# A change to a kernel

A Trainium2 kernel in raw Bass. Each change is traced through the code before it is run; then its result is given, and at the end why.

## The inputs

From the reference program:

~~~python
kernel_name = 'mk_gnn_preln_d2_gnn_r8_3df9b3'
~~~

The reference program's inputs, by name, type and shape:

~~~text
x: float32 [6250, 128]
src: int32 [106250]
dst: int32 [106250]
edge_attr_128: float32 [106250, 128]
L0_gnn_W_l1: float32 [128, 128]
L0_gnn_b_l1: float32 [128]
L0_gnn_W_r1: float32 [128, 128]
L0_gnn_W_l2: float32 [128, 128]
L0_gnn_b_l2: float32 [128]
L0_gnn_W_r2: float32 [128, 128]
L0_gnn_W_l3: float32 [128, 128]
L0_gnn_b_l3: float32 [128]
L0_gnn_W_r3: float32 [128, 128]
L1_gnn_mw1: float32 [256, 128]
L1_gnn_mb1: float32 [128]
L1_gnn_uw1: float32 [256, 128]
L1_gnn_ub1: float32 [128]
L1_gnn_uw2: float32 [128, 128]
L1_gnn_ub2: float32 [128]
~~~

## The kernel

This version passes the check below. Parts that the changes do not touch are left out, as marked.

~~~python
from contextlib import ExitStack
import concourse.bass as bass
from concourse import mybir
F32 = mybir.dt.float32
BF16 = mybir.dt.bfloat16
F16 = mybir.dt.float16
I32 = mybir.dt.int32
U32 = mybir.dt.uint32
ALU = mybir.AluOpType
ACT = mybir.ActivationFunctionType
AX_X = mybir.AxisListType.X
P = 128
N = 6250
D = 128
E = 106250
EPS = 1e-5
NTILE = -(-N // P)
NP = NTILE * P
JC = 4
CH = JC * P
NCH = -(-NTILE // JC)
JL = NTILE - (NCH - 1) * JC
BT = 3
W = 31
NT = -(-E // (P * BT)) * BT
NB = NT // BT
EP = NT * P
PAD_DST = 8191
HOTS = 4
HALF = 2 * BT
NHALF = -(-NT // HALF)
CW = 10
GT = 12
G = 100
RG = 5
NR = 9
R0 = 7
NG = NR * RG
NC = NG * GT
SPLIT = R0 * RG * GT
KW = NTILE * CW
KEYS = KW + NTILE
KS = KEYS + KEYS % 2
LB = 6
NPAIR = 4
NBANK = 3
FAR = 1.0e6
PIECE = [10, 10, 10, 10, 9]
NPIECE = len(PIECE)
RING = 2
DB = 4
DEGREE_AT = [12, 26, 40]
ADD_AT = [2, 4, 6, 8, 10]
NA = NP + G
assert sum(PIECE) == NTILE and KW <= 512 and RG * G <= 512 and NC * P <= E and GT % BT == 0 and GT % LB == 0
assert len(DEGREE_AT) * DB == GT and len(ADD_AT) == RG and ADD_AT[-1] < DEGREE_AT[0] and PAD_DST >= NP + W
ROUNDS = [R0, NR, NR, 0]
ROUNDS_BEFORE = [sum(ROUNDS[:l]) for l in range(4)]
FIRST = [r * RG * GT // BT for r in ROUNDS]
BLOCKS = [NB - f for f in FIRST]
BLOCKS_BEFORE = [sum(BLOCKS[:l]) for l in range(5)]
STEPS = [r * NTILE for r in ROUNDS]
LEAD, STEP_NUM, STEP_DEN = 90, 2, 5
BLOCK_FROM, BLOCK_NUM, BLOCK_DEN, BLOCK_TAIL = 13, 22, 5, 4
def steps_done(l, i):
    if l > 0:
        return i + 1
    counting = max(0, min(i, NC - 1) - LEAD + 1) * STEP_NUM // STEP_DEN
    return min(STEPS[0], counting + max(0, i - NC + 1))
def block_tick(l, n):
    if l > 0:
        return (n + 2) * STEPS[l] // (BLOCKS[l] + 1) - 1
    i = BLOCK_FROM + n * BLOCK_NUM // BLOCK_DEN
    in_count = (NC - BLOCK_FROM) * BLOCK_DEN // BLOCK_NUM
    return i if n < in_count else NC + BLOCK_TAIL * (n - in_count + 1)
TICKS = [NC + STEPS[0] - steps_done(0, NC - 1), STEPS[1], STEPS[2], 0]
assert all(block_tick(l, BLOCKS[l] - 1) < TICKS[l] and steps_done(l, TICKS[l] - 1) == STEPS[l] for l in range(3))
def ticks(l):
    n = 0
    for i in range(TICKS[l]):
        n0 = n
        while n < BLOCKS[l] and block_tick(l, n) <= i:
            n += 1
        yield i, range(n0, n), range(steps_done(l, i - 1) if i else 0, steps_done(l, i))
LAPS = 6
def slot(l, n):
    g = BLOCKS_BEFORE[l] + n
    return g % LAPS, g // LAPS
def after(eng, sem, value):
    if value > 0:
        eng.wait_ge(sem, value)
def staggered(*stages):
    for at in range(NCH + max(lag for lag, _ in stages)):
        for lag, stage in stages:
            if 0 <= at - lag < NCH:
                c = at - lag
                stage(c, c % 2, JC if c < NCH - 1 else JL)
def gnn_kernel(nc, x, src_t, dst_t, dst_first, tile_first, edge_T, WlT, bl, WrT, mw1, mb1, uw1, ub1, uw2, ub2, out):
    with ExitStack() as ctx:
        def sb(name, shape, dt=F32):
            return ctx.enter_context(nc.sbuf_tensor(name, shape, dt))
        def sem(name):
            return ctx.enter_context(nc.semaphore(name))
        bank = [ctx.enter_context(nc.psum_tensor(f"bank{b}", [P, 512], F32)) for b in range(8)]
        table = [nc.dram_tensor(f"table{l}", [NP, D], F32).ap() for l in range(4)]
        counts = nc.dram_tensor("counts", [NG, P, NTILE * G], F16).ap()
        ident = sb("ident", [P, P])
        ones = sb("ones", [P, P])
        ones_h = sb("ones_h", [P, P], BF16)
# ... lines 110 to 135 left out
        onehot = sb("onehot", [P, HOTS, BT, W])
        onehot_h = onehot[:, :, :, :].rearrange("p k t w -> p (k t w)").bitcast(BF16).rearrange(
            "p (k t w h) -> p k t w h", k=HOTS, t=BT, h=2)
        PIECES, PAIRS, LOWS, DEGS = RING * RG * PIECE[0] * G, NPAIR * KS, 2 * LB * P, DB * RG * G
        region = sb("region", [P, PIECES + PAIRS + LOWS + DEGS], BF16)
        ring = region[:, 0:PIECES].bitcast(F16).rearrange("p (q b n) -> p q b n", q=RING, b=RG)
        pairhot = region[:, PIECES:PIECES + PAIRS].rearrange("p (k n) -> p k n", k=NPAIR)
        lowhot = region[:, PIECES + PAIRS:PIECES + PAIRS + LOWS].rearrange("p (k j n) -> p k j n", k=2, j=LB)
        degree_hot = region[:, PIECES + PAIRS + LOWS:].rearrange("p (j b n) -> p j b n", j=DB, b=RG)
        EF, PRE = 2 * HALF * P, 2 * BT * D
        efT = region[:, 0:2 * EF].bitcast(F32).rearrange("p (q n) -> p q n", q=2)
        pre = region[:, 2 * EF:2 * EF + 2 * PRE].bitcast(F32).rearrange("p (q n) -> p q n", q=2)
        msg = region[:, 2 * EF + 2 * PRE:2 * EF + 4 * PRE].bitcast(F32).rearrange("p (q t d) -> p q t d", q=2, t=BT)
        scratch = region[:, :].bitcast(I32)
        wides = [KS, NT, NT, NC, NC, NC + 2, NC, NC, NC, NC, NT, NT]
        iota_i, dst_i, first_i, src_high, src_low, start_i, own_i, carry_i, offset_i, valid_i, outside_i, real_i = (
            scratch[:, sum(wides[:n]):sum(wides[:n + 1])] for n in range(len(wides)))
        start_f, own, carry, offset, valid, outside, real = (
            a.bitcast(F32) for a in (start_i, own_i, carry_i, offset_i, valid_i, outside_i, real_i))
        rest_rows = gath[:, 0:2 * JC, :].rearrange("p (q j) d -> p q j d", q=2)
        dense_sum = sb("dense_sum", [P, RG * G])
        SHARED = 2 * NTILE * G
# ... lines 158 to 173 left out
        const_built = sem("const_built")
        prep = sem("prep")
        PREP_PLACES, PREP_LEFT = 8, 40
        prep_act = sem("prep_act")
        left_sum = sem("left_sum")
        flag_ready = sem("flag_ready")
        gathered = [sem(f"gathered{s}") for s in range(LAPS * BT)]
        onehot_ready = sem("onehot_ready")
        block_summed = sem("block_summed")
        added = sem("added")
        lowhot_ready = sem("lowhot_ready")
        pairhot_ready = sem("pairhot_ready")
        starts_ready = sem("starts_ready")
# ... lines 187 to 190 left out
        counts_in = [sem(f"counts_in{q}") for q in range(RING)]
        piece_used = sem("piece_used")
        degree_hot_ready = sem("degree_hot_ready")
        degree_hot_used = sem("degree_hot_used")
        round_drained = sem("round_drained")
        dense_added = sem("dense_added")
        ef_in = [sem("ef_in0"), sem("ef_in1")]
        edge_mm = sem("edge_mm")
        pre_ready = sem("pre_ready")
        msg_ready = sem("msg_ready")
        acc_zeroed = sem("acc_zeroed")
        degree_zeroed = sem("degree_zeroed")
        out_written = [sem("out_written0"), sem("out_written1")]
# ... lines 204 to 206 left out
        LN = ["stats_ready", "var_ready", "std_ready", "rstd_ready", "y_ready", "hn_ready", "turned", "hT_ready"]
        CONV = ["agg_ready", "z_mm", "z_ready", "turned", "rows_ready", "res_ready"]
        PARTS = ["part0_ready", "part1_ready", "rest_ready", "parts_ready"]
        USED = [LN + PARTS, CONV + PARTS, CONV + PARTS, LN + ["agg_ready", "z_mm", "z_ready", "x1_ready", "hn_turned", "row_mm", "rows_ready", "h_added", "ub2_added"],
                ["z_mm", "z_ready", "row_mm", "rows_ready"]]
        USED[1] = USED[1] + ["sums_done", "degree_ready", "inverse_ready"]
        st = [{n: sem(f"n{k}_{n}") for n in names} for k, names in enumerate(USED)]
        LEFT = ["idx", "gathered", "onehot", "summed", "added"]
        lf = [{n: sem(f"left{l}_{n}") for n in LEFT + (["ef_in", "edge_mm", "pre", "msg"] if l == 3 else [])} for l in range(4)]
        def apart(eng):
            eng.sem_inc(passed, 1)
        def cols(c, n):
            return slice(c * CH, c * CH + n * P)
        def node_rows(t, c, n):
            return t[cols(c, n), :].rearrange("(j p) d -> p j d", p=P)
        def by_tile(b, n):
            return bank[b][:, 0:n * P].rearrange("p (j d) -> p j d", j=n)
        def kept(c, n):
            return acc[:, 1, cols(c, n)].rearrange("p (j d) -> p j d", j=n)
        def kept_rows(c, q, n):
            return kept(c, n)
        def hn_rows(c, q, n):
            return hn[:, q, 0:n]
        def rows_rows(c, q, n):
            return rows[:, q, 0:n]
        def count_bank(t):
            return bank[2 + t % NBANK][:, 0:KW].rearrange("p (h w) -> p h w", h=NTILE)
        def sum_bank(ordinal):
            return bank[6 - ordinal % 2][:, 0:RG * G]
        def piece_slot(l, r, p):
            x = NPIECE * (ROUNDS_BEFORE[l] + r) + p
            return x, x % RING
        block = ctx.enter_context(nc.Block())
        @block.sync
        def _(sp):
            sp.dma_start(dst_i, dst_t).then_inc(edges_in, 16)
# ... lines 243 to 256 left out
            def write_table(l, s, ready, of):
                def stage(c, q, n):
                    sp.wait_ge(s[ready], c + 1)
                    sp.dma_start(node_rows(table[l], c, n), of(c, q, n)).then_inc(table_in[l][q], 16)
                return stage
            staggered((0, write_table(0, st[0], "hn_ready", kept_rows)))
            def load_piece(l, r, p):
                at, w = sum(PIECE[:p]), PIECE[p]
                x, q = piece_slot(l, r, p)
                after(sp, piece_used, x - RING + 1)
                sp.dma_start(ring[:, q, :, 0:w * G],
                             counts[bass.ds(RG * r, RG), :, at * G:(at + w) * G].rearrange("b p n -> p b n")
                             ).then_inc(counts_in[q], 16)
            def load_edges(h):
                w = min(HALF, NT - h * HALF) * P
                after(sp, edge_mm, 2 * (h - 1))
                sp.dma_start(efT[:, h % 2, 0:w], edge_T[:, bass.ds(h * HALF * P, w)]).then_inc(ef_in[h % 2], 16)
            for l in range(4):
                if l < 3:
                    for r in range(ROUNDS[l]):
                        for p in range(NPIECE):
                            if l == 0 and p == 0:
                                groups = RG * (r + 1)
                                for k in range(2):
                                    sp.wait_ge(counts_out[k], 16 * ((groups + 1 - k) // 2))
                            if not (l > 0 and r == 0 and p < RING):
                                load_piece(l, r, p)
                    if l == 0:
                        for k in range(2):
                            sp.wait_ge(counts_out[k], 16 * ((NG + 1 - k) // 2))
                else:
                    for h in range(2, NHALF):
                        load_edges(h)
                sp.wait_ge(flag_ready, 1)
                n_left = sp.value_load(left_flag[0:1, 0:1], min_val=0, max_val=EP)
                with sp.If(n_left > 0):
                    s = lf[l]
                    with sp.Fori(0, NT) as t:
                        sp.wait_ge(s["added"], NCH * t + 1)
                        apart(sp)
                        sp.dma_start(idx_left[:, :], src_t[:, bass.ds(t, 1)],
                                     allow_slow_non_contiguous=True).then_inc(s["idx"], 16)
                        if l == 3:
                            sp.dma_start(ef_left, edge_T[:, bass.ds(t * P, P)]).then_inc(s["ef_in"], 16)
                    sp.wait_ge(s["added"], NCH * NT + 1)
                if l < 2:
                    for p in range(RING):
                        load_piece(l + 1, 0, p)
                elif l == 2:
                    sp.wait_ge(piece_used, NPIECE * ROUNDS_BEFORE[3])
                    for h in range(2):
                        load_edges(h)
                if l < 2:
                    staggered((0, write_table(l + 1, st[l + 1], "rows_ready", rows_rows)))
                elif l == 2:
                    def load_x(c, q, n):
                        after(sp, st[3]["x1_ready"], c - 1)
                        sp.dma_start(xin[:, q, 0:n], node_rows(x, c, n)).then_inc(x_in[q], 16)
                    staggered((9, write_table(3, st[3], "rows_ready", rows_rows)), (0, load_x))
            def write_out(c, q, n):
                sp.wait_ge(st[4]["rows_ready"], c + 1)
                sp.dma_start(node_rows(out, c, n), rows[:, q, 0:n]).then_inc(out_written[q], 16)
            staggered((0, write_out))
# ... lines 320 to 322 left out
        def _(pool):
# ... lines 324 to 332 left out
            def first_rest(s, of, to):
                def stage(c, q, n):
                    pool.wait_ge(s["part0_ready"], c + 1)
                    after(pool, s["parts_ready"], c - 1)
                    after(pool, s["part1_ready"], c - 1)
                    nc.gpsimd.tensor_tensor(to[:, q, 0:n], of(c, q, n), parts[:, 0, c * JC:c * JC + n, :], ALU.subtract).then_inc(s["rest_ready"], 1)
                return stage
            def third_part(s, of):
                def stage(c, q, n):
                    pool.wait_ge(s["part1_ready"], c + 1)
                    nc.gpsimd.tensor_tensor(parts[:, 2, c * JC:c * JC + n, :], of[:, q, 0:n], parts[:, 1, c * JC:c * JC + n, :],
                                            ALU.subtract).then_inc(s["parts_ready"], 1)
                return stage
            def zero(s):
                def stage(c, q, n):
                    pool.wait_ge(s["z_mm"], c + 1)
                    end = NA if c == NCH - 1 else (c + 1) * CH
                    nc.gpsimd.memset(acc[:, 0, c * CH:end], 0.0).then_inc(acc_zeroed, 1)
                return stage
            def add_h(c, q, n):
                pool.wait_ge(st[3]["hn_ready"], c + 1)
                nc.gpsimd.tensor_tensor(kept(c, n), kept(c, n), hn[:, q, 0:n], ALU.add).then_inc(st[3]["h_added"], 1)
            def add_ub2(c, q, n):
                pool.wait_ge(st[3]["h_added"], c + 1)
                nc.gpsimd.tensor_tensor(kept(c, n), kept(c, n), ub2_all[:, :, :].to_broadcast([P, n, D]), ALU.add).then_inc(st[3]["ub2_added"], 1)
            def at_least_one(c, q, n):
                if c == 0:
                    pool.wait_ge(st[1]["sums_done"], 1)
                to = acc[:, 1, cols(c, n)]
                nc.gpsimd.tensor_scalar(to, to, 1.0, None, ALU.max).then_inc(st[1]["degree_ready"], 1)
            pool.wait_ge(edges_in, 64)
            nc.gpsimd.memset(shared[:, :].bitcast(F32), 0.0).then_inc(starts_ready, 1)
            for l in range(4):
# ... lines 366 to 376 left out
                for n in range(BLOCKS[l]):
# ... lines 378 to 382 left out
                    apart(pool)
                    for j in range(BT):
                        t = BT * (FIRST[l] + n) + j
                        pool.indirect_dma_start(
                            out=gath[:, BT * place + j, :], out_offset=None, in_=table[l],
                            in_offset=bass.IndirectOffsetOnAxis(ap=src_sb[:, t:t + 1].bitcast(U32), axis=0),
                        ).then_inc(gathered[BT * place + j], 16)
                pool.wait_ge(flag_ready, 1)
                n_left = pool.value_load(left_flag[0:1, 0:1], min_val=0, max_val=EP)
                with pool.If(n_left > 0):
                    s = lf[l]
                    with pool.Fori(0, NT) as t:
                        pool.wait_ge(s["idx"], 16 * t + 16)
                        apart(pool)
                        pool.indirect_dma_start(
                            out=gath_left, out_offset=None, in_=table[l],
                            in_offset=bass.IndirectOffsetOnAxis(ap=idx_left[:, 0:1].bitcast(U32), axis=0),
                        ).then_inc(s["gathered"], 16)
        @block.scalar
        def _(act):
            act.wait_ge(const_built, 5)
            nc.scalar.copy(iota_h[:, :], iota_i).then_inc(prep_act, 1)
            def deviation(s):
                def stage(c, q, n):
                    act.wait_ge(s["var_ready"], c + 1)
                    nc.scalar.activation(std[:, q, 0:n], meanvar[:, q, 0:n, 1], ACT.Sqrt, bias=eps_col[:, 0:1]).then_inc(s["std_ready"], 1)
                return stage
            def positive(c, q, n):
                act.wait_ge(st[0]["y_ready"], c + 1)
                nc.scalar.activation(kept(c, n), kept(c, n), ACT.Relu).then_inc(st[0]["hn_ready"], 1)
            def features(s, turned, b):
                def stage(c, q, n):
                    act.wait_ge(s[turned], c + 1)
                    nc.scalar.copy(hT[:, cols(c, n)], bank[b + q][:, 0:n * P]).then_inc(s["hT_ready"], 1)
                return stage
            def second_part(s, of):
                def stage(c, q, n):
                    act.wait_ge(s["rest_ready"], c + 1)
                    nc.scalar.copy(parts[:, 1, c * JC:c * JC + n, :], of[:, q, 0:n]).then_inc(s["part1_ready"], 1)
                return stage
            def first_part(c, q, n):
                act.wait_ge(st[0]["hn_ready"], c + 1)
                nc.scalar.copy(parts[:, 0, c * JC:c * JC + n, :], kept(c, n)).then_inc(st[0]["part0_ready"], 1)
# ... lines 426 to 428 left out
            for l in range(4):
                if l == 0:
                    act.wait_ge(prep, PREP_PLACES)
                    act.wait_ge(starts_ready, 1)
                    for t in range(NC):
# ... lines 434 to 438 left out
                        after(act, counts_ready, t)
                        nc.scalar.copy(stage[:, g % 2, :, bass.ds(at, CW)], count_bank(t)).then_inc(counts_ready, 1)
                        if t % GT == GT - 1:
                            act.wait_ge(counts_ready, t + 1)
                            act.dma_start(counts[g], stage[:, g % 2].rearrange("p h w -> p (h w)")).then_inc(counts_out[g % 2], 16)
                elif l == 3:
                    for n in range(NB):
                        act.wait_ge(pre_ready, n + 1)
                        after(act, block_summed, BLOCKS_BEFORE[3] + n - 1)
                        nc.scalar.activation(msg[:, n % 2], pre[:, n % 2].rearrange("p (t d) -> p t d", t=BT),
                                             ACT.Silu).then_inc(msg_ready, 1)
                if l == 3:
                    act.wait_ge(flag_ready, 1)
                    n_left = act.value_load(left_flag[0:1, 0:1], min_val=0, max_val=EP)
                    with act.If(n_left > 0):
                        s = lf[3]
                        with act.Fori(0, NT) as t:
                            act.wait_ge(s["pre"], t + 1)
                            nc.scalar.activation(msg_left, pre_left, ACT.Silu).then_inc(s["msg"], 1)
                elif l < 2:
                    s = st[l + 1]
                    def convolved(c, q, n):
                        act.wait_ge(s["z_mm"], c + 1)
                        to = hT[:, cols(c, n)] if l == 0 else z[:, q, 0:n * P]
                        if l == 1:
                            after(act, s["res_ready"], c - 1)
                        nc.scalar.activation(to, bank[q][:, 0:n * P], ACT.Relu, bias=bcol[:, l:l + 1]).then_inc(s["z_ready"], 1)
                    def by_rows(c, q, n):
                        act.wait_ge(s["turned"], c + 1)
                        after(act, table_in[l + 1][q], 16 * (c // 2))
                        after(act, s["rest_ready"], c - 1)
                        nc.scalar.copy(rows[:, q, 0:n], by_tile(2 + q, n)).then_inc(s["rows_ready"], 1)
                        nc.scalar.copy(parts[:, 0, c * JC:c * JC + n, :], by_tile(2 + q, n)).then_inc(s["part0_ready"], 1)
                    staggered((4, second_part(s, hn)), (2, by_rows), (0, convolved))
                else:
                    s = st[3]
                    def convolved(c, q, n):
                        act.wait_ge(s["z_mm"], c + 1)
                        after(act, s["turned"], c - 1)
                        nc.scalar.activation(z[:, q, 0:n * P], bank[q][:, 0:n * P], ACT.Identity, bias=bcol[:, 2:3]).then_inc(s["z_ready"], 1)
                    def normalised(c, q, n):
                        act.wait_ge(s["y_ready"], c + 1)
                        after(act, s["hn_turned"], c - 1)
                        after(act, s["h_added"], c - 1)
                        for j in range(n):
                            m = nc.scalar.activation(hn[:, q, j, :], kept(c, n)[:, j, :], ACT.Relu, scale=rstd[:, q, j:j + 1], bias=shift[:, q, j:j + 1])
                        m.then_inc(s["hn_ready"], 1)
                    staggered((7, features(s, "hn_turned", 4)), (5, normalised), (4, deviation(s)), (0, convolved))
            s = st[4]
            def updated(c, q, n):
                act.wait_ge(s["z_mm"], c + 1)
                after(act, s["row_mm"], c - 1)
                nc.scalar.activation(z[:, q, 0:n * P], bank[q][:, 0:n * P], ACT.Silu, bias=bcol[:, 3:4]).then_inc(s["z_ready"], 1)
            staggered((0, updated))
        @block.tensor
        def _(pe):
            pe.wait_ge(const_built, 5)
            def turn_rows(s, of, turned, b):
                def stage(c, q, n):
                    pe.wait_ge(s["hn_ready"], c + 1)
                    after(pe, s["hT_ready"], c - 1)
                    for j in range(n):
                        m = nc.tensor.transpose(bank[b + q][:, j * P:(j + 1) * P], of(c, q, n)[:, j, :], ident[:, :])
                    m.then_inc(s[turned], 1)
                return stage
            staggered((0, turn_rows(st[0], kept_rows, "turned", 2)))
            pe.wait_ge(st[0]["hT_ready"], NCH)
            pe.wait_ge(prep, PREP_LEFT)
            nc.tensor.matmul(bank[7][:, 0:1], ones[:, :], left_n[:, :], start=True, stop=True).then_inc(left_sum, 1)
            pe.wait_ge(consts_in, 16 * 11)
            pe.wait_ge(flag_ready, 1)
            def sum_block(l, n, rows_of):
                done = BLOCKS_BEFORE[l] + n
                place, fills = slot(l, n)
                pe.wait_ge(onehot_ready, done + 1)
                after(pe, added, done - 1)
                for j in range(BT):
                    t = BT * place + j
                    if l < 3:
                        pe.wait_ge(gathered[t], 16 * fills + 16)
                    mm = nc.tensor.matmul(bank[n % 2][:, 0:W], rows_of(t, j), onehot[:, n % HOTS, j, :], start=(j == 0), stop=(j == BT - 1))
                if l == 0:
                    for j in range(BT):
                        mm = nc.tensor.matmul(bank[n % 2][:, W:2 * W], ones_h[:, :], onehot_h[:, n % HOTS, j, :, 1], start=(j == 0), stop=(j == BT - 1))
                mm.then_inc(block_summed, 1)
            def low_of(t):
                return lowhot[:, t // LB % 2, t % LB, :]
            def count_tile(t):
                if t % LB == 0:
                    pe.wait_ge(lowhot_ready, t // LB + 1)
                pe.wait_ge(pairhot_ready, t + 1)
                after(pe, counts_ready, t - NBANK + 1)
                mm = nc.tensor.matmul(count_bank(t), low_of(t), pairhot[:, t % NPAIR, 0:KW].rearrange("p (h w) -> p h w", h=NTILE),
                                      start=True, stop=(t == 0))
                if t > 0:
                    mm = nc.tensor.matmul(count_bank(t)[:, :, 0:1], low_of(t - 1),
                                          pairhot[:, (t - 1) % NPAIR, KW:KEYS].rearrange("p (h o) -> p h o", o=1), start=False, stop=True)
                mm.then_inc(tile_counted, 1)
            def dense_step(l, d):
                r, hi = d // NTILE, d % NTILE
                ordinal = ROUNDS_BEFORE[l] + r
                p = hi // PIECE[0]
                h = hi % PIECE[0]
                x, q = piece_slot(l, r, p)
                if h == 0:
                    pe.wait_ge(counts_in[q], 16 * (x // RING + 1))
                if hi == 0:
                    after(pe, round_drained, ordinal - 1)
                if hi % JC == 0 and r == 0:
                    pe.wait_ge(st[l]["parts_ready"], hi // JC + 1)
                for a in range(3):
                    mm = nc.tensor.matmul(sum_bank(ordinal).rearrange("p (b n) -> p b n", b=RG), parts[:, a, hi, :],
                                          ring[:, q, :, h * G:(h + 1) * G],
                                          start=(hi == 0 and a == 0), stop=(hi == NTILE - 1 and a == 2))
                if h == PIECE[p] - 1:
                    mm.then_inc(piece_used, 1)
                if l == 0 and hi in DEGREE_AT:
                    b = DEGREE_AT.index(hi)
                    pe.wait_ge(degree_hot_ready, len(DEGREE_AT) * r + b + 1)
                    if b == 0:
                        after(pe, dense_added, RG * r)
                    for j in range(DB):
                        mm = nc.tensor.matmul(bank[7][:, 0:RG * G], ones_h[:, :], degree_hot[:, j].rearrange("p b n -> p (b n)"),
                                              start=(b == 0 and j == 0), stop=(b == len(DEGREE_AT) - 1 and j == DB - 1))
                    mm.then_inc(degree_hot_used, 1)
            def edge_products(n):
                h = n // 2
                if n % 2 == 0:
                    pe.wait_ge(ef_in[h % 2], 16 * (h // 2) + 16)
                after(pe, pre_ready, n - 1)
                for j in range(BT):
                    t = (n % 2) * BT + j
                    mm = nc.tensor.matmul(bank[4 + n % 2][:, j * D:(j + 1) * D], efT[:, h % 2, t * P:(t + 1) * P],
                                          mw[:, 1, :], start=True, stop=True)
                mm.then_inc(edge_mm, 1)
            for l in range(4):
                for i, blocks, steps in ticks(l):
                    if l == 0 and i < NC:
                        count_tile(i)
                    for n in blocks:
                        sum_block(l, n, lambda t, j: gath[:, t, :])
                    for d in steps:
                        dense_step(l, d)
                if l == 3:
                    edge_products(0)
                    for n in range(NB):
                        if n + 1 < NB:
                            edge_products(n + 1)
                        pe.wait_ge(msg_ready, n + 1)
                        sum_block(3, n, lambda t, j, n=n: msg[:, n % 2, j, :])
                n_left = pe.value_load(left_flag[0:1, 0:1], min_val=0, max_val=EP)
                with pe.If(n_left > 0):
                    s = lf[l]
                    with pe.Fori(0, NT) as t:
                        if l == 3:
                            pe.wait_ge(s["ef_in"], 16 * t + 16)
                            nc.tensor.matmul(bank[5][:, 0:D], ef_left, mw[:, 1, :], start=True, stop=True).then_inc(s["edge_mm"], 1)
                            pe.wait_ge(s["msg"], t + 1)
                        else:
                            pe.wait_ge(s["gathered"], 16 * t + 16)
                        for c in range(NCH):
                            w = min(CH, NP - c * CH)
                            pe.wait_ge(s["onehot"], NCH * t + c + 1)
                            mm = nc.tensor.matmul(bank[4][:, 0:w], gath_left if l < 3 else msg_left, hot_left[:, 0:w],
                                                  start=True, stop=True)
                            if l == 0:
                                mm = nc.tensor.matmul(bank[5][:, 0:w], ones[:, :], hot_left[:, 0:w], start=True, stop=True)
                            mm.then_inc(s["summed"], 1)
                    pe.wait_ge(s["added"], NCH * NT + 1)
                if l == 3:
                    break
                s = st[l + 1]
                def convolve(c, q, n):
                    pe.wait_ge(s["agg_ready"], c + 1)
                    after(pe, s["z_ready"], c - 1)
                    nc.tensor.matmul(bank[q][:, 0:n * P], wl[:, l, :], acc[:, 0, cols(c, n)], start=True, stop=False)
                    nc.tensor.matmul(bank[q][:, 0:n * P], wr[:, l, :], hT[:, cols(c, n)], start=False, stop=True).then_inc(s["z_mm"], 1)
                def turn_features(c, q, n):
                    pe.wait_ge(s["res_ready"] if l == 1 else s["z_ready"], c + 1)
                    after(pe, s["part0_ready"] if l < 2 else s["x1_ready"], c - 1)
                    for j in range(n):
                        of = z[:, q, j * P:(j + 1) * P] if l == 2 else hT[:, c * CH + j * P:c * CH + (j + 1) * P]
                        mm = nc.tensor.transpose(bank[2 + q][:, j * P:(j + 1) * P], of, ident[:, :])
                    mm.then_inc(s["turned"], 1)
                def message_rows(c, q, n):
                    pe.wait_ge(s["hT_ready"], c + 1)
                    after(pe, s["rows_ready"], c - 1)
                    for j in range(n):
                        to = bank[6 + q][:, j * P:(j + 1) * P]
                        mm = nc.tensor.matmul(to, hT[:, c * CH + j * P:c * CH + (j + 1) * P], mw[:, 0, :], start=True, stop=True)
                    mm.then_inc(s["row_mm"], 1)
                if l < 2:
                    staggered((2, turn_features), (0, convolve))
# ... lines 632 to 634 left out
            s = st[4]
            pe.wait_ge(added, BLOCKS_BEFORE[4])
            def update(c, q, n):
                after(pe, s["z_ready"], c - 1)
                nc.tensor.matmul(bank[q][:, 0:n * P], uw[:, 0, :], hT[:, cols(c, n)], start=True, stop=False)
                nc.tensor.matmul(bank[q][:, 0:n * P], uw[:, 1, :], acc[:, 0, cols(c, n)], start=False, stop=True).then_inc(s["z_mm"], 1)
            def update_rows(c, q, n):
                pe.wait_ge(s["z_ready"], c + 1)
                after(pe, s["rows_ready"], c - 1)
                for j in range(n):
                    to = bank[2 + q][:, j * P:(j + 1) * P]
                    mm = nc.tensor.matmul(to, z[:, q, j * P:(j + 1) * P], uw2_sb[:, :], start=True, stop=True)
                mm.then_inc(s["row_mm"], 1)
            staggered((2, update_rows), (0, update))
        @block.vector
        def _(dve):
# ... lines 651 to 653 left out
                def stage(c, q, n):
                    before(c, q, n)
                    of = kept(c, n)
                    for j in range(n):
                        m = nc.vector.bn_stats(stats[:, q, j, :], of[:, j, :])
                    m.then_inc(s["stats_ready"], 1)
                    dve.wait_ge(s["stats_ready"], c + 1)
                    after(dve, s["std_ready"], c - 1)
                    for j in range(n):
                        m = nc.vector.bn_aggr(meanvar[:, q, j, :], stats[:, q, j, :])
                    m.then_inc(s["var_ready"], 1)
                return stage
            def normalise(c, q, n):
                s = st[0]
                dve.wait_ge(s["std_ready"], c + 1)
                nc.vector.reciprocal(rstd[:, q, 0:n], std[:, q, 0:n]).then_inc(s["rstd_ready"], 1)
                dve.wait_ge(s["rstd_ready"], c + 1)
                for j in range(n):
                    to = kept(c, n)[:, j, :]
                    m = nc.vector.tensor_scalar(to, to, meanvar[:, q, j, 0:1], rstd[:, q, j:j + 1], ALU.subtract, ALU.mult)
                m.then_inc(s["y_ready"], 1)
            def x_loaded(c, q, n):
                dve.wait_ge(x_chunk_in[c], 16)
            def first_rest(s, of, to):
                def stage(c, q, n):
                    dve.wait_ge(s["part0_ready"], c + 1)
                    after(dve, s["parts_ready"], c - 1)
                    after(dve, s["part1_ready"], c - 1)
                    nc.vector.tensor_tensor(to[:, q, 0:n], of(c, q, n), parts[:, 0, c * JC:c * JC + n, :], ALU.subtract).then_inc(s["rest_ready"], 1)
                return stage
# ... lines 684 to 697 left out
            def step(ins):
                steps[0] += 1
                ins.then_inc(prep, 1)
                dve.wait_ge(prep, steps[0])
# ... lines 702 to 757 left out
            for l in range(4):
                R = 2 if l == 0 else 1
                def hot(n):
                    after(dve, block_summed, BLOCKS_BEFORE[l] + n - HOTS + 1)
                    b = rel[:, bass.ds(FIRST[l] + n, 1), :].rearrange("p o t -> p t o").to_broadcast([P, BT, W])
                    nc.vector.tensor_tensor(onehot[:, n % HOTS], iota_w, b, ALU.is_equal).then_inc(onehot_ready, 1)
                def add(n):
                    if n == 0:
                        dve.wait_ge(acc_zeroed, NCH * (l + 1))
                    done = BLOCKS_BEFORE[l] + n
                    w0 = dve.value_load(first_row[0:1, bass.ds(FIRST[l] + n, 1)], min_val=0, max_val=N - 1)
                    dve.wait_ge(block_summed, done + 1)
                    after(dve, added, done)
                    to = acc[:, 0:R, bass.ds(w0, W)]
                    nc.vector.tensor_tensor(to, to, bank[n % 2][:, 0:R * W].rearrange("p (r w) -> p r w", r=R), ALU.add).then_inc(added, 1)
                def drain_round(r):
                    ordinal = ROUNDS_BEFORE[l] + r
                    dve.wait_ge(piece_used, NPIECE * (ordinal + 1))
                    after(dve, dense_added, RG * ordinal)
                    for b in range(RG):
                        m = nc.vector.scalar_tensor_tensor(out=dense_sum[:, b * G:(b + 1) * G], in0=iota_f[:, 0:G],
                                                           scalar=width[:, RG * r + b:RG * r + b + 1], in1=sum_bank(ordinal)[:, b * G:(b + 1) * G],
                                                           op0=ALU.is_lt, op1=ALU.mult)
                    m.then_inc(round_drained, 1)
# ... lines 782 to 795 left out
                def low_hot(b):
                    if b > 1:
                        dve.wait_ge(tile_counted, LB * (b - 1) + 1)
                    of = low[:, b * LB:(b + 1) * LB].rearrange("p (j o) -> p j o", o=1).to_broadcast([P, LB, P])
                    among = iota_h[:, 0:P].rearrange("p (o n) -> p o n", o=1).to_broadcast([P, LB, P])
                    nc.vector.tensor_tensor(lowhot[:, b % 2], among, of, ALU.is_equal).then_inc(lowhot_ready, 1)
                def pair_hot(t):
                    after(dve, tile_counted, t - NPAIR + 2)
                    nc.vector.tensor_scalar(pairhot[:, t % NPAIR, :], iota_h[:, :], key[:, t:t + 1], None, ALU.is_equal).then_inc(pairhot_ready, 1)
                def hot_degree(r, b):
                    after(dve, degree_hot_used, len(DEGREE_AT) * r + b)
                    among = iota_f[:, 0:G].rearrange("p (o n) -> p o n", o=1).to_broadcast([P, RG, G])
                    for j in range(DB):
                        of = group_rel[:, RG * r:RG * (r + 1), b * DB + j:b * DB + j + 1].to_broadcast([P, RG, G])
                        m = nc.vector.tensor_tensor(degree_hot[:, j], among, of, ALU.is_equal)
                    m.then_inc(degree_hot_ready, 1)
# ... lines 812 to 823 left out
                    dve.wait_ge(st[0]["rest_ready"], NCH)
                    nc.vector.memset(acc[:, 1, :], 0.0).then_inc(degree_zeroed, 1)
                    dve.wait_ge(degree_zeroed, 1)
                def add_features(n):
                    dve.wait_ge(edge_mm, n + 1)
                    place, fills = slot(3, n)
                    for j in range(BT):
                        dve.wait_ge(gathered[BT * place + j], 16 * fills + 16)
                    after(dve, msg_ready, n - 1)
                    nc.vector.tensor_tensor(pre[:, n % 2], bank[4 + n % 2][:, 0:BT * D],
                                            gath[:, BT * place:BT * (place + 1), :].rearrange("p t d -> p (t d)"), ALU.add).then_inc(pre_ready, 1)
                summed = 0
                for i, blocks, steps in ticks(l):
                    if l == 0 and i < NC:
                        if i % LB == 0 and 0 < i < NC - LB:
                            low_hot(i // LB + 1)
# ... lines 840 to 862 left out
                    for k in range(2):
                        dve.wait_ge(counts_out[k], 16 * ((NG + 1 - k) // 2))
                if l == 3:
                    for n in range(NB):
                        hot(n)
                        add_features(n)
                        if n:
                            add(n - 1)
                    add(NB - 1)
                n_left = dve.value_load(left_flag[0:1, 0:1], min_val=0, max_val=EP)
                dve.wait_ge(added, BLOCKS_BEFORE[l + 1])
                with dve.If(n_left > 0):
                    s = lf[l]
                    nc.vector.memset(hot_left, 0.0).then_inc(s["added"], 1)
                    with dve.Fori(0, NT) as t:
                        if l == 3:
                            dve.wait_ge(s["edge_mm"], t + 1)
                            dve.wait_ge(s["gathered"], 16 * t + 16)
                            nc.vector.tensor_tensor(pre_left, bank[5][:, 0:D], gath_left, ALU.add).then_inc(s["pre"], 1)
                        for c in range(NCH):
                            w = min(CH, NP - c * CH)
                            dve.wait_ge(s["added"], NCH * t + c + 1)
                            nc.vector.tensor_scalar(hot_left, iota_f[:, :], float(CH * c), left[:, bass.ds(t, 1)],
                                                    ALU.add, ALU.is_equal).then_inc(s["onehot"], 1)
                            dve.wait_ge(s["summed"], NCH * t + c + 1)
                            to = acc[:, 0, c * CH:c * CH + w]
                            m = nc.vector.tensor_tensor(to, to, bank[4][:, 0:w], ALU.add)
                            if l == 0:
                                to = acc[:, 1, c * CH:c * CH + w]
                                m = nc.vector.tensor_tensor(to, to, bank[5][:, 0:w], ALU.add)
                            m.then_inc(s["added"], 1)
                    dve.wait_ge(s["added"], NCH * NT + 1)
                if l == 3:
                    break
# ... lines 897 to 899 left out
                def inverse(c, q, n):
                    dve.wait_ge(s["degree_ready"], c + 1)
                    to = acc[:, 1, cols(c, n)]
                    nc.vector.reciprocal(to, to).then_inc(s["inverse_ready"], 1)
                def average(c, q, n):
                    if l == 0:
                        dve.wait_ge(s["inverse_ready"], c + 1)
                    to = acc[:, 0, cols(c, n)]
                    nc.vector.tensor_tensor(to, to, acc[:, 1, cols(c, n)], ALU.mult).then_inc(s["agg_ready"], 1)
                def add_input(c, q, n):
                    dve.wait_ge(s["z_ready"], c + 1)
                    to = hT[:, cols(c, n)]
                    nc.vector.tensor_tensor(to, z[:, q, 0:n * P], to, ALU.add).then_inc(s["res_ready"], 1)
                def residual(c, q, n):
                    dve.wait_ge(s["turned"], c + 1)
                    dve.wait_ge(x_in[q], 16 * (c // 2) + 16)
                    nc.vector.tensor_tensor(kept(c, n), xin[:, q, 0:n], by_tile(2 + q, n), ALU.add).then_inc(s["x1_ready"], 1)
                    dve.wait_ge(s["x1_ready"], c + 1)
                def scale_and_shift(c, q, n):
                    dve.wait_ge(s["std_ready"], c + 1)
                    after(dve, s["hn_ready"], c - 1)
                    nc.vector.reciprocal(rstd[:, q, 0:n], std[:, q, 0:n]).then_inc(s["rstd_ready"], 1)
                    dve.wait_ge(s["rstd_ready"], c + 1)
                    nc.vector.scalar_tensor_tensor(out=shift[:, q, 0:n], in0=meanvar[:, q, 0:n, 0], scalar=-1.0, in1=rstd[:, q, 0:n],
                                                   op0=ALU.mult, op1=ALU.mult).then_inc(s["y_ready"], 1)
                def with_bias(c, q, n):
                    dve.wait_ge(s["row_mm"], c + 1)
                    after(dve, table_in[3][q], 16 * (c // 2))
                    nc.vector.tensor_tensor(rows[:, q, 0:n], by_tile(6 + q, n), mb1_all[:, :, :].to_broadcast([P, n, D]),
                                            ALU.add).then_inc(s["rows_ready"], 1)
                if l == 0:
                    staggered((1, average), (0, inverse))
# ... lines 932 to 936 left out
            def result(c, q, n):
                dve.wait_ge(s["row_mm"], c + 1)
                dve.wait_ge(st[3]["ub2_added"], c + 1)
                after(dve, out_written[q], 16 * (c // 2))
                nc.vector.tensor_tensor(rows[:, q, 0:n], by_tile(2 + q, n), kept(c, n), ALU.add).then_inc(s["rows_ready"], 1)
            staggered((0, result))
def kernel(**inputs):
# ... lines 944 to 949 left out
    edge_T = np.zeros((D, EP), a["edge_attr_128"].dtype)
# ... lines 951 to 967 left out
    args = [nc.dram_tensor(f"in_{n}", v.shape, mybir.dt.from_np(v.dtype), kind="ExternalInput").ap() for n, v in arrays.items()]
    out = nc.dram_tensor("out", (NP, D), F32, kind="ExternalOutput").ap()
# ... lines 970 to 973 left out
~~~

## The check

Each version is built for the chip and then run in the instruction-level simulator with its race detector on. The run must end, and the outputs must be finite and agree with the reference within bounds. A version can fail by a data race, a semaphore race, a deadlock, NaN or inf, wrong values, a read of memory that it has not written, or a refusal by the build. The simulator fills memory that was never written with NaN and refuses most reads of bytes that still belong to an earlier tile.

## Change 1, to the kernel above

~~~diff
--- before.py
+++ after.py
@@ -26,7 +26,13 @@
 NB = NT // BT
 EP = NT * P
 PAD_DST = 8191
-HOTS = 4
+HOTS = 6
+SUMS = 8
+NPRE = 4
+AHEAD = 4
+EDGE_BANKS = 6
+NEF = 6
+ADD_LAG = 3
 HALF = 2 * BT
 NHALF = -(-NT // HALF)
 CW = 10
@@ -82,7 +88,7 @@
         while n < BLOCKS[l] and block_tick(l, n) <= i:
             n += 1
         yield i, range(n0, n), range(steps_done(l, i - 1) if i else 0, steps_done(l, i))
-LAPS = 6
+LAPS = 8
 def slot(l, n):
     g = BLOCKS_BEFORE[l] + n
     return g % LAPS, g // LAPS
@@ -142,10 +148,10 @@
         pairhot = region[:, PIECES:PIECES + PAIRS].rearrange("p (k n) -> p k n", k=NPAIR)
         lowhot = region[:, PIECES + PAIRS:PIECES + PAIRS + LOWS].rearrange("p (k j n) -> p k j n", k=2, j=LB)
         degree_hot = region[:, PIECES + PAIRS + LOWS:].rearrange("p (j b n) -> p j b n", j=DB, b=RG)
-        EF, PRE = 2 * HALF * P, 2 * BT * D
-        efT = region[:, 0:2 * EF].bitcast(F32).rearrange("p (q n) -> p q n", q=2)
-        pre = region[:, 2 * EF:2 * EF + 2 * PRE].bitcast(F32).rearrange("p (q n) -> p q n", q=2)
-        msg = region[:, 2 * EF + 2 * PRE:2 * EF + 4 * PRE].bitcast(F32).rearrange("p (q t d) -> p q t d", q=2, t=BT)
+        EF, PRE = NEF * HALF * P, NPRE * BT * D
+        efT = region[:, 0:2 * EF].bitcast(F32).rearrange("p (q n) -> p q n", q=NEF)
+        pre = region[:, 2 * EF:2 * EF + 2 * PRE].bitcast(F32).rearrange("p (q n) -> p q n", q=NPRE)
+        msg = region[:, 2 * EF + 2 * PRE:2 * EF + 4 * PRE].bitcast(F32).rearrange("p (q t d) -> p q t d", q=NPRE, t=BT)
         scratch = region[:, :].bitcast(I32)
         wides = [KS, NT, NT, NC, NC, NC + 2, NC, NC, NC, NC, NT, NT]
         iota_i, dst_i, first_i, src_high, src_low, start_i, own_i, carry_i, offset_i, valid_i, outside_i, real_i = (
@@ -177,7 +183,7 @@
         prep_act = sem("prep_act")
         left_sum = sem("left_sum")
         flag_ready = sem("flag_ready")
-        gathered = [sem(f"gathered{s}") for s in range(LAPS * BT)]
+        gathered = [sem(f"gathered{s}") for s in range(LAPS)]
         onehot_ready = sem("onehot_ready")
         block_summed = sem("block_summed")
         added = sem("added")
@@ -194,7 +200,7 @@
         degree_hot_used = sem("degree_hot_used")
         round_drained = sem("round_drained")
         dense_added = sem("dense_added")
-        ef_in = [sem("ef_in0"), sem("ef_in1")]
+        ef_in = [sem(f"ef_in{q}") for q in range(NEF)]
         edge_mm = sem("edge_mm")
         pre_ready = sem("pre_ready")
         msg_ready = sem("msg_ready")
@@ -233,6 +239,9 @@
             return bank[2 + t % NBANK][:, 0:KW].rearrange("p (h w) -> p h w", h=NTILE)
         def sum_bank(ordinal):
             return bank[6 - ordinal % 2][:, 0:RG * G]
+        def sum_slot(n, at, w):
+            at += n // 2 % (SUMS // 2) * 2 * W
+            return bank[n % 2][:, at:at + w]
         def piece_slot(l, r, p):
             x = NPIECE * (ROUNDS_BEFORE[l] + r) + p
             return x, x % RING
@@ -269,8 +278,8 @@
                              ).then_inc(counts_in[q], 16)
             def load_edges(h):
                 w = min(HALF, NT - h * HALF) * P
-                after(sp, edge_mm, 2 * (h - 1))
-                sp.dma_start(efT[:, h % 2, 0:w], edge_T[:, bass.ds(h * HALF * P, w)]).then_inc(ef_in[h % 2], 16)
+                after(sp, edge_mm, 2 * (h - NEF + 1))
+                sp.dma_start(efT[:, h % NEF, 0:w], edge_T[:, bass.ds(h * HALF * P, w)]).then_inc(ef_in[h % NEF], 16)
             for l in range(4):
                 if l < 3:
                     for r in range(ROUNDS[l]):
@@ -285,7 +294,7 @@
                         for k in range(2):
                             sp.wait_ge(counts_out[k], 16 * ((NG + 1 - k) // 2))
                 else:
-                    for h in range(2, NHALF):
+                    for h in range(NEF, NHALF):
                         load_edges(h)
                 sp.wait_ge(flag_ready, 1)
                 n_left = sp.value_load(left_flag[0:1, 0:1], min_val=0, max_val=EP)
@@ -304,7 +313,7 @@
                         load_piece(l + 1, 0, p)
                 elif l == 2:
                     sp.wait_ge(piece_used, NPIECE * ROUNDS_BEFORE[3])
-                    for h in range(2):
+                    for h in range(NEF):
                         load_edges(h)
                 if l < 2:
                     staggered((0, write_table(l + 1, st[l + 1], "rows_ready", rows_rows)))
@@ -386,7 +395,7 @@
                         pool.indirect_dma_start(
                             out=gath[:, BT * place + j, :], out_offset=None, in_=table[l],
                             in_offset=bass.IndirectOffsetOnAxis(ap=src_sb[:, t:t + 1].bitcast(U32), axis=0),
-                        ).then_inc(gathered[BT * place + j], 16)
+                        ).then_inc(gathered[place], 16)
                 pool.wait_ge(flag_ready, 1)
                 n_left = pool.value_load(left_flag[0:1, 0:1], min_val=0, max_val=EP)
                 with pool.If(n_left > 0):
@@ -444,8 +453,8 @@
                 elif l == 3:
                     for n in range(NB):
                         act.wait_ge(pre_ready, n + 1)
-                        after(act, block_summed, BLOCKS_BEFORE[3] + n - 1)
-                        nc.scalar.activation(msg[:, n % 2], pre[:, n % 2].rearrange("p (t d) -> p t d", t=BT),
+                        after(act, block_summed, BLOCKS_BEFORE[3] + n - NPRE + 1)
+                        nc.scalar.activation(msg[:, n % NPRE], pre[:, n % NPRE].rearrange("p (t d) -> p t d", t=BT),
                                              ACT.Silu).then_inc(msg_ready, 1)
                 if l == 3:
                     act.wait_ge(flag_ready, 1)
@@ -511,15 +520,15 @@
                 done = BLOCKS_BEFORE[l] + n
                 place, fills = slot(l, n)
                 pe.wait_ge(onehot_ready, done + 1)
-                after(pe, added, done - 1)
+                after(pe, added, done - SUMS + 1)
+                if l < 3:
+                    pe.wait_ge(gathered[place], 16 * BT * (fills + 1))
                 for j in range(BT):
                     t = BT * place + j
-                    if l < 3:
-                        pe.wait_ge(gathered[t], 16 * fills + 16)
-                    mm = nc.tensor.matmul(bank[n % 2][:, 0:W], rows_of(t, j), onehot[:, n % HOTS, j, :], start=(j == 0), stop=(j == BT - 1))
+                    mm = nc.tensor.matmul(sum_slot(n, 0, W), rows_of(t, j), onehot[:, n % HOTS, j, :], start=(j == 0), stop=(j == BT - 1))
                 if l == 0:
                     for j in range(BT):
-                        mm = nc.tensor.matmul(bank[n % 2][:, W:2 * W], ones_h[:, :], onehot_h[:, n % HOTS, j, :, 1], start=(j == 0), stop=(j == BT - 1))
+                        mm = nc.tensor.matmul(sum_slot(n, W, W), ones_h[:, :], onehot_h[:, n % HOTS, j, :, 1], start=(j == 0), stop=(j == BT - 1))
                 mm.then_inc(block_summed, 1)
             def low_of(t):
                 return lowhot[:, t // LB % 2, t % LB, :]
@@ -564,11 +573,11 @@
             def edge_products(n):
                 h = n // 2
                 if n % 2 == 0:
-                    pe.wait_ge(ef_in[h % 2], 16 * (h // 2) + 16)
-                after(pe, pre_ready, n - 1)
+                    pe.wait_ge(ef_in[h % NEF], 16 * (h // NEF) + 16)
+                after(pe, pre_ready, n - EDGE_BANKS + 1)
                 for j in range(BT):
                     t = (n % 2) * BT + j
-                    mm = nc.tensor.matmul(bank[4 + n % 2][:, j * D:(j + 1) * D], efT[:, h % 2, t * P:(t + 1) * P],
+                    mm = nc.tensor.matmul(bank[2 + n % EDGE_BANKS][:, j * D:(j + 1) * D], efT[:, h % NEF, t * P:(t + 1) * P],
                                           mw[:, 1, :], start=True, stop=True)
                 mm.then_inc(edge_mm, 1)
             for l in range(4):
@@ -580,12 +589,14 @@
                     for d in steps:
                         dense_step(l, d)
                 if l == 3:
-                    edge_products(0)
+                    pe.wait_ge(st[3]["rows_ready"], NCH)
+                    for n in range(AHEAD):
+                        edge_products(n)
                     for n in range(NB):
-                        if n + 1 < NB:
-                            edge_products(n + 1)
+                        if n + AHEAD < NB:
+                            edge_products(n + AHEAD)
                         pe.wait_ge(msg_ready, n + 1)
-                        sum_block(3, n, lambda t, j, n=n: msg[:, n % 2, j, :])
+                        sum_block(3, n, lambda t, j, n=n: msg[:, n % NPRE, j, :])
                 n_left = pe.value_load(left_flag[0:1, 0:1], min_val=0, max_val=EP)
                 with pe.If(n_left > 0):
                     s = lf[l]
@@ -769,7 +780,7 @@
                     dve.wait_ge(block_summed, done + 1)
                     after(dve, added, done)
                     to = acc[:, 0:R, bass.ds(w0, W)]
-                    nc.vector.tensor_tensor(to, to, bank[n % 2][:, 0:R * W].rearrange("p (r w) -> p r w", r=R), ALU.add).then_inc(added, 1)
+                    nc.vector.tensor_tensor(to, to, sum_slot(n, 0, R * W).rearrange("p (r w) -> p r w", r=R), ALU.add).then_inc(added, 1)
                 def drain_round(r):
                     ordinal = ROUNDS_BEFORE[l] + r
                     dve.wait_ge(piece_used, NPIECE * (ordinal + 1))
@@ -827,10 +838,9 @@
                 def add_features(n):
                     dve.wait_ge(edge_mm, n + 1)
                     place, fills = slot(3, n)
-                    for j in range(BT):
-                        dve.wait_ge(gathered[BT * place + j], 16 * fills + 16)
-                    after(dve, msg_ready, n - 1)
-                    nc.vector.tensor_tensor(pre[:, n % 2], bank[4 + n % 2][:, 0:BT * D],
+                    dve.wait_ge(gathered[place], 16 * BT * (fills + 1))
+                    after(dve, msg_ready, n - NPRE + 1)
+                    nc.vector.tensor_tensor(pre[:, n % NPRE], bank[2 + n % EDGE_BANKS][:, 0:BT * D],
                                             gath[:, BT * place:BT * (place + 1), :].rearrange("p t d -> p (t d)"), ALU.add).then_inc(pre_ready, 1)
                 summed = 0
                 for i, blocks, steps in ticks(l):
@@ -866,9 +876,10 @@
                     for n in range(NB):
                         hot(n)
                         add_features(n)
-                        if n:
-                            add(n - 1)
-                    add(NB - 1)
+                        if n >= ADD_LAG:
+                            add(n - ADD_LAG)
+                    for n in range(NB - ADD_LAG, NB):
+                        add(n)
                 n_left = dve.value_load(left_flag[0:1, 0:1], min_val=0, max_val=EP)
                 dve.wait_ge(added, BLOCKS_BEFORE[l + 1])
                 with dve.If(n_left > 0):
~~~

### Trace

1. The diff, in order.
 - Constants: HOTS 4→6, LAPS 6→8, and new SUMS=8, NPRE=4, AHEAD=4, EDGE_BANKS=6, NEF=6, ADD_LAG=3.
 - `efT`, `pre` and `msg` are resized inside `region`.
 - `gathered` goes from 18 semaphores to 8, one per place. `ef_in` goes from 2 to 6.
 - `sum_slot` puts four 62-column slots in each of banks 0 and 1.
 - `load_edges` gets a ring of 6, and SP preloads 6.
 - Gather increments go to `gathered[place]`.
 - ACT's `msg` ring becomes 4.
 - `sum_block` gets a looser `added` wait and one gathered wait.
 - `edge_products` uses banks 2 to 7, four blocks ahead, after a new `rows_ready` wait.
 - DVE `add` reads `sum_slot`; `add_features` uses the new rings; layer 3 adds lag by three.

2. Space in `region`. NTILE=49, KW=490, KEYS=539, KS=540. PIECES=2·5·10·100=10000, PAIRS=2160, LOWS=1536, DEGS=2000, total 15696 bf16 elements. EF=6·6·128=4608, so efT covers 0:9216. PRE=4·3·128=1536, so pre covers 9216:12288 and msg 12288:15360. All fits in 15696. Outside the region, onehot grows by 2·3·31·4=744 B. The `gath` declaration is left out; if sized by LAPS·BT it grows by 3072 B. The SBUF total cannot be formed. Semaphores fall by 10 and rise by 4.

3. Who last used those region bytes? SP loads efT after `sp.wait_ge(piece_used, NPIECE * ROUNDS_BEFORE[3])`, so every ring piece has been consumed. pairhot, lowhot and degree_hot belong to layer 0. DVE writes pre after `edge_mm`, which follows `ef_in` and so that wait. Closed.

4. efT ring. Loads h=0..5 have a bound of at most 0. h=6 waits for edge_mm ≥ 2·(6−6+1)=2, so blocks 0 and 1, the readers of half 0, are done. The last is h=138 (NT=831, NHALF=139): 384 columns, slot 0, wait 266, and half 132 was read by blocks 264 and 265. PE waits 16·(138//6)+16=384, which is 24 fills. Exact.

5. `gathered[place]`. Three DMAs add 48 per fill. Block 0 waits 48; the second fill waits 96. A full multiple of 48 needs all three DMAs provided the next fill is issued only after the consumer's wait. The gate before a refill is among lines 378 to 382, left out. The Trainium skill's DMA page says only the full count means the data landed, and the new waits ask for it.

6. pre and msg rings. `add_features(4)` waits msg_ready ≥ 1, so ACT has read pre slot 0. ACT's msg for n=4 waits block_summed ≥ 331+1, so PE has read msg slot 0. For n=276 the waits are 273 and 331+273, both naming block 272, the previous user. Closed.

7. onehot ring. `hot(6)` waits block_summed ≥ base+1, so slot 0 has been used by block 0. The index restarts per layer, but `dve.wait_ge(added, BLOCKS_BEFORE[l + 1])` sits between layers. Closed.

8. Edge banks 2 to 7. Block 6 reuses bank 2 and waits pre_ready ≥ 1, so block 0's bank has been read. At entry, banks 6 and 7 were read by `with_bias`, covered by `rows_ready` at NCH. Banks 4 and 5 were read by `features`, whose hT_ready precedes each `message_rows`. Banks 2 and 3 were read by `residual`, which precedes the normalisation feeding those features. The new wait closes the entry.

9. Deadlock in layer 3? PE issues products 0..3, then product n+4 before sum n. Product n+4 needs pre_ready ≥ n−1, that is pre up to block n−2. DVE at block n needs msg n−4, whose ACT step needs sum n−8. `add(n-3)` needs sum n−3, which on PE follows product n+1, needing pre up to block n−5. Each wait points backwards. The tail adds 274, 275 and 276 follow add_features(276). No cycle.

10. Sum slots by bytes. Block 0: bank 0, columns 0:62. Block 2: bank 0, 62:124. Block 4: 124:186. Block 6: 186:248. Block 8 returns to 0:62 and waits added ≥ 1, so block 0 was read. Block 9 waits 2, and its predecessor is block 1. Bytes are safe. `start=True` clears bits of the whole bank but not data, and each group finishes before the next starts on PE, so finished sums survive.

11. Does PE write a bank that DVE is reading? The old wait was `after(pe, added, done - 1)`: block 2 needed added ≥ 1, so bank 0's earlier sum had been read. The new wait is `after(pe, added, done - SUMS + 1)`: block 2 has bound −5 and does not wait, block 7 has bound 0, block 8 waits for 1. So block 2 may write bank 0, columns 62 up, while DVE's `add(0)` reads bank 0, columns 0 up, on the same 128 partitions.

12. Does another wait order these? PE's block 2 waits onehot_ready ≥ 3, set by `hot(2)`, whose bound block_summed ≥ −3 is no wait, and on its gathered count. `add(0)` waits block_summed ≥ 1, which orders it behind block 0 only. In layers 0 to 2 the DVE call order is left out, so an order by queue cannot be claimed there.

13. Layer 3 is printed. DVE runs hot(n), add_features(n), add(n−3), then hot(n+1), add_features(n+1), add(n−2). PE's sum n waits msg_ready ≥ n+1, onehot_ready and added ≥ 331+n−7. The lag of 3 makes add(n−3) use the opposite bank, but add(n−2) uses bank n%2, the one PE writes for sum n. For n=10: sum 10 needs added for blocks 0..2; add(8) needs block_summed ≥ 331+9. The two meet in bank 0, columns 62:93 against 0:31, with no wait between them either way. In the other direction, sum 10's onehot, msg and pre waits end at add_features(10), which DVE issues before add(8).

14. What the hardware makes of it. The Trainium skill's PSUM page states that a TensorE write and a VectorE access to one bank and quadrant at once raise PSUM_COLLISION, disjoint columns included, and that guarding must be by bank. The old waits did that for banks 0 and 1; the new one guards slots only. Elsewhere the changed code stays exclusive by bank.

15. Weighing. Region bytes, ring counts, edge banks and wait order close. The SBUF total and the gather gate stay unseen. The one fault shown is the dropped bank exclusion in banks 0 and 1: possible from layer 0's block 2, and explicit in layer 3. Values stay right at byte level, so a detector that worked only on bytes would let it pass. The check counts a PSUM bank conflict as a data race, so that is the forecast, with real doubt about whether an actual overlap is flagged.

Verdict before the run: it fails with a data race (chance of passing: 43 in 100).

### Result

The version failed with a data race.

~~~text
PsumBankConflict: PSUM bank conflict (core 0): PE WRITE(bank1) and the earlier DVE READ(bank1) both use PSUM bank 1, partitions 0-31, and nothing orders them: the earlier instruction is DVE instruction #1195 and engine PE is only synchronized with DVE instructions through #1194.
Prior Instruction I-35580 : DVE TensorTensor out=[dt.float32@acc_set:R[DVE_tmp_35583][[12744, 128], [6372, 2], [1, 31]]] in=[dt.float32@acc_set:R[DVE_tmp_35583][[12744, 128], [6372, 2], [1, 31]], dt.float32@bank1_set+186:[[512, 128], [1, 62]]] op=AluOpType.add  update:S[added]++1
Current Instruction I-22859 :  PE Matmult wait:S[gathered1]>=768 out=[dt.float32@bank1_set:[[512, 128], [1, 31]]] in=[dt.float32@onehot_set+93:[[558, 128], [1, 31]], dt.float32@gath_set+384:[[3072, 128], [1, 128]]] start_tensor_calc=True stop_tensor_calc=False tile_size=(128, 128) tile_position=(0, 0) 
~~~

## Trying a fix

Step 11 found this fault. `gathered1>=768` is fill 15 of place 1, layer 0's block 121; its bound is 114. The DVE read at bank 1 column 186 fits `add(119)`. The bank guard `done - 1` asks for 120, covering it.

~~~diff
--- before.py
+++ after.py
@@ -521,5 +521,5 @@
                 place, fills = slot(l, n)
                 pe.wait_ge(onehot_ready, done + 1)
-                after(pe, added, done - SUMS + 1)
+                after(pe, added, done - 1)
                 if l < 3:
                     pe.wait_ge(gathered[place], 16 * BT * (fills + 1))
~~~

Within a layer, each sum from n=2 on now waits for the addition of block n−2, the last earlier user of its bank. In layer 3 that addition follows `add_features(n + 1)`, which needs product n+1, issued before sum n, and msg n−2, so no cycle arises. No space is added. The remaining doubt is the left-out gather gate and DVE call order, where the stop at block 121 may have hidden a later fault. Chance of passing: 87 in 100.

The patched version passed the check.

The run confirms that `done - 1` restores bank order; it ran in the simulator, not on a chip. The patch cures the fault. It gives up the overlap of up to eight unadded sums, so `sum_slot`'s four places per bank bring no extra depth. The forecast's "msg n−2" is a count: `msg_ready` ≥ n−2 names block n−3. Its `add_features(n + 1)` has no counterpart for sum 276. No printed line shows another place to mend.

## Why change 1 failed

The rule, from the Trainium skill's PSUM page, is exclusion per bank and quadrant, disjoint columns included. The passing kernel's `after(pe, added, done - 1)` kept it: with two banks in turn, each sum waited for the add of the block two earlier. A chip would be harmed whenever the two overlap: that page measures `PSUM_COLLISION`, status 1004 and wrong read data.

The trace in hindsight. Steps 11 and 14 decided it: the loosened `added` wait guards slots, while the rule is per bank and quadrant, and these matmuls write all four quadrants. Recounted and correct: 331 for `BLOCKS_BEFORE[3]`, 266 and 384 for the last `load_edges`, the slot columns and step 13's 331+9.

Step 12 left layer 0 open because the DVE call order is left out; the message settles it with a layer 0 pair that nothing orders. It names block 121, so the run does not bear out the onset at block 2 that steps 11 and 15 held possible. Step 12 also passed over PE's `lowhot_ready` and `pairhot_ready` waits in `count_tile`, which can order earlier pairs through DVE's queue; whether they do rests on the left-out call order. The failing run stopped before the layer 3 pair of step 13. In the patched version sum 10 waits for `added` ≥ 331+9, which includes `add(8)`. Step 15's doubt whether disjoint columns are flagged is settled: they are. Step 5's gather gate rested on left-out lines.

To carry over. When a change packs several live results into one PSUM bank and loosens the reuse wait to match the slots, check that TensorE's next write is still ordered after every earlier VectorE or ScalarE access to that bank in the quadrants it writes, not only those to its own columns.
